# A change to a kernel

A Trainium2 kernel in raw Bass. Each change is traced through the code before it is run; then its result is given, and at the end why.

## The inputs

The reference program's inputs, by name, type and shape:

~~~text
L0_attn_x: float32 [8, 1024, 128]
L0_attn_proj_w: float32 [2, 128, 512]
L0_attn_proj_b: float32 [2, 512]
L0_attn_reto_w: float32 [2, 128, 128]
L0_attn_reto_b: float32 [2, 128]
L0_attn_ln1_g: float32 [2, 128]
L0_attn_ln1_b: float32 [2, 128]
L0_attn_ln2_g: float32 [2, 128]
L0_attn_ln2_b: float32 [2, 128]
L0_attn_ffn1_w: float32 [2, 128, 512]
L0_attn_ffn1_b: float32 [2, 512]
L0_attn_ffn2_w: float32 [2, 512, 128]
L0_attn_ffn2_b: float32 [2, 128]
L0_attn_lnf_g: float32 [128]
L0_attn_lnf_b: float32 [128]
L0_ffn_weights: float32 [128, 128]
L0_ffn_scale: float32 [128]
L0_ffn_bias: float32 [128]
~~~

## The kernel

This version passes the check below. Parts that the changes do not touch are left out, as marked.

~~~python
from contextlib import ExitStack
import numpy as np
import concourse.bass as bass
from concourse import mybir
P = 128
BATCH, LENGTH, WIDTH = 8, 1024, 128
HEADS, LAYERS, HIDDEN = 16, 2, 512
DH = WIDTH // HEADS
STREAMS = 2
TILES = BATCH // STREAMS
GROUP = TILES * P
STEPS = LENGTH // P
CHUNK = 32
CHUNKS = P // CHUNK
QUAD = 4
OUTS = 4
HC = HIDDEN // P
EPS = 1e-5
CLIP = 100.0
# ... lines 20 to 23 left out
DEPTH = [HALF - c % (CHUNKS // HALVES) * CHUNK for c in range(CHUNKS)]
S_AT = [QUAD * sum(DEPTH[:c]) for c in range(CHUNKS)]
S_HALF = QUAD * sum(DEPTH) // HALVES
COL_G1, COL_B1, COL_G2, COL_B2 = 0, 2, 4, 6
COL_PB = 8
COL_F1B = COL_PB + LAYERS * OUTS
COLS = COL_F1B + LAYERS * HC
ROW_RB, ROW_F2B, ROW_LG, ROW_LB, ROW_SC, ROW_BI = 0, 2, 4, 5, 6, 7
ROWS = 8
C_DQ, C_DK, C_SM, C_BM, C_ID, C_CM = 0, P, 2 * P, 3 * P, 4 * P, 5 * P
C_JM = C_CM + S_HALF
CONSTS = C_JM + QUAD
# ... lines 36 to 39 left out
class Turn:
    def __init__(self, i, c):
        self.i, self.c = i, c
    def after(self, n):
        return Turn(self.i, self.c + n)
    @property
    def stream(self):
        return self.c % STREAMS
    @property
    def layer(self):
        return (self.c // STREAMS) % LAYERS
    def count(self, per, k=0):
        return self.i * (PHASES * per) + (per * self.c + k)
    def past(self, n=1):
        return not isinstance(self.i, int) or PHASES * self.i + self.c >= n
    def past_groups(self, n=1):
        return not isinstance(self.i, int) or self.group(1) >= n
    @property
    def last_time(self):
        return isinstance(self.i, int) and PHASES * self.i + self.c >= PHASES * (STEPS - 1)
    @property
    def final(self):
        return isinstance(self.i, int) and PHASES * self.i + self.c == PHASES * STEPS - 1
    def group(self, per, k=0):
        return self.i * (STREAMS * per) + (per * (self.c // PHASES * STREAMS + self.stream) + k)
    def step(self, per, k=0):
        return self.i * per + (per * (self.c // PHASES) + k)
def retention_ffn(nc, x, columns, rows, consts, proj_w, reto_w, ffn1_w, ffn2_w, sign_w, out):
    x_v = x.rearrange("(s j) (t p) d -> s t p j d", s=STREAMS, p=P)
    out_v = out.rearrange("(s j) (t p) d -> s t p j d", s=STREAMS, p=P)
    with ExitStack() as ctx:
# ... lines 71 to 74 left out
        def sem(name):
            return ctx.enter_context(nc.semaphore(name))
        col = sb("col", [P, COLS])
        row = sb("row", [P, ROWS, WIDTH])
        con = sb("con", [P, CONSTS])
        wp = sb("wp", [P, LAYERS, OUTS * P])
        wp_g = sb("wp_g", [P, LAYERS, OUTS * P])
        wp_h = sb("wp_h", [P, LAYERS, OUTS * P], F32R)
        wp_l = sb("wp_l", [P, LAYERS, OUTS * P], F32R)
        w1 = sb("w1", [P, LAYERS, HIDDEN])
        w1_g = sb("w1_g", [P, LAYERS, HIDDEN])
        w1_h = sb("w1_h", [P, LAYERS, HIDDEN], F32R)
        w1_l = sb("w1_l", [P, LAYERS, HIDDEN], F32R)
        w2 = sb("w2", [P, LAYERS, HC, WIDTH])
        wo_in = sb("wo_in", [P, LAYERS, WIDTH])
        wo = sb("wo", [P, LAYERS, WIDTH])
        ws_in = sb("ws_in", [P, WIDTH])
        ws_ge = sb("ws_ge", [P, WIDTH])
        ws = sb("ws", [P, WIDTH])
        pbias = sb("pbias", [P, LAYERS * OUTS])
        hbias = sb("hbias", [P, LAYERS])
        f1bias = sb("f1bias", [P, LAYERS * HC])
        xin = [sb(f"xin{s}", [P, TILES, WIDTH]) for s in range(STREAMS)]
        X = [sb(f"X{s}", [P, TILES, WIDTH]) for s in range(STREAMS)]
        XO = [sb(f"XO{s}", [P, TILES, WIDTH]) for s in range(STREAMS)]
        XRB = [sb(f"XRB{s}", [P, TILES, WIDTH]) for s in range(STREAMS)]
        OUT = [sb(f"OUT{s}", [P, TILES, WIDTH]) for s in range(STREAMS)]
# ... lines 102 to 106 left out
        vv2, vv3, vv4, rs2, rs3, rs4 = (sb(n, [P, TILES]) for n in ("vv2", "vv3", "vv4", "rs2", "rs3", "rs4"))
        power = sb("power", [P, TILES])
        Z1, Z2, Z4 = (sb(f"Z{n}", [P, TILES, WIDTH]) for n in (1, 2, 4))
        z1_h, z2_h, z1_l, z2_l = (sb(n, [P, GROUP], F32R) for n in ("z1_h", "z2_h", "z1_l", "z2_l"))
        z4_t = sb("z4_t", [P, GROUP])
        Y3, YG, YS, YB, YC = (sb(n, [P, TILES, WIDTH]) for n in ("Y3", "YG", "YS", "YB", "YC"))
        U3 = [sb(f"U3{s}", [P, TILES, WIDTH]) for s in range(STREAMS)]
        q_in, k_in, v_in, xo_in, th = (sb(n, [P, TILES, P]) for n in ("q_in", "k_in", "v_in", "xo_in", "th"))
        qd = sb("qd", [P, TILES, P])
        qx = sb("qx", [P, QUAD, TILES, P])
        kx = sb("kx", [P, TILES * CHUNKS, QUAD, CHUNK])
        kt = sb("kt", [P, TILES, WIDTH])
        vt = sb("vt", [P, TILES, WIDTH])
        vh = sb("vh", [P, TILES, WIDTH])
        vx = sb("vx", [P, TILES, CHUNKS, QUAD, CHUNK])
        S = [sb(f"S{n}", [P, HALVES * S_HALF]) for n in range(2)]
        gate = sb("gate", [P, TILES, P])
        gated = sb("gated", [P, TILES, P])
        state = sb("state", [P, LAYERS, STREAMS, TILES, WIDTH])
        state_sum = sb("state_sum", [P, TILES, WIDTH])
        half_state = sb("half_state", [P, TILES, WIDTH])
        hid = sb("hid", [P, HC, TILES, P])
        R = [bank(f"R{n}") for n in range(3)]
        RET = bank("RET")
# ... lines 131 to 143 stand in the diff
        ln2, z2_ok, z2_t, z2_hok, z2_lok = (sem(n) for n in ("ln2", "z2_ok", "z2_t", "z2_hok", "z2_lok"))
        projected, proj_out = sem("projected"), sem("proj_out")
        kt_ok, qd_ok, kx_act, kx_dve, qx_ok, x0_ok = (
            sem(n) for n in ("kt_ok", "qd_ok", "kx_act", "kx_dve", "qx_ok", "x0_ok"))
        tm_t, vt_ok, vh_ok, vx_ok = sem("tm_t"), sem("vt_ok"), sem("vh_ok"), sem("vx_ok")
        scored, masked, ret_done = sem("scored"), sem("masked"), sem("ret_done")
        half_summed, half_ok = sem("half_summed"), sem("half_ok")
        summed, sum_out, state_ok = sem("summed"), sem("sum_out"), sem("state_ok")
        gate_ok, gated_ok, reto_done, res1 = (sem(n) for n in ("gate_ok", "gated_ok", "reto_done", "res1"))
        xb1, xb2 = sem("xb1"), sem("xb2")
        ffn1_done, gelu_ok, ffn2_done, res2 = (sem(n) for n in ("ffn1_done", "gelu_ok", "ffn2_done", "res2"))
        ln3, y3_ok, yg_ok, u3_ok, ln4, z4_ok, z4_tt, z4_tok = (
            sem(n) for n in ("ln3", "y3_ok", "yg_ok", "u3_ok", "ln4", "z4_ok", "z4_tt", "z4_tok"))
# ... lines 157 to 164 stand in the diff
            return ap.unsqueeze(1).to_broadcast([P, TILES, ap.shape[-1]])
        def run(eng, play):
            play(Turn(0, -1), True, False, None, None, None)
            for c in range(PHASES):
                play(Turn(0, c), True, True, Turn(0, 2) if c == 3 else None, None, None)
            def turns(i, count):
                for c in range(PHASES):
                    play(Turn(i, c), c < count, True, *(
                        (None, Turn(i, -2), None), (Turn(i, -1), None, Turn(i, -2)),
                        (None, Turn(i, -1), None), (Turn(i, 2), None, Turn(i, -1)))[c])
            with eng.Fori(1, STEPS - 1) as i:
                turns(i, PHASES)
            last = STEPS - 1
            turns(last, PHASES - 1)
            play(Turn(last, PHASES), False, False, Turn(last, 3), Turn(last, 2), None)
            play(Turn(last, PHASES + 1), False, False, None, Turn(last, 3), Turn(last, 2))
            play(Turn(last, PHASES + 2), False, False, None, None, Turn(last, 3))
# ... lines 182 to 197 stand in the diff
                sp.wait_ge(xrb_ok, before.group(1, 1))
                for s in range(STREAMS):
                    sp.dma_start(xin[s][:, :, :], x_v[s, ahead:][i]).then_inc(x_in[s], 16)
            loads(0, 1)
            with sp.Fori(0, STEPS - 2) as i:
                loads(i, 2)
                sp.wait_ge(out_ok, Turn(i, STREAMS - 1).group(1, 1))
                for s in reversed(range(STREAMS)):
                    sp.dma_start(out_v[s, i], OUT[s][:, :, :]).then_inc(stored[s], 16)
            for t in range(STEPS - 2, STEPS):
                for s in range(STREAMS):
                    sp.wait_ge(out_ok, Turn(t, s).group(1, 1))
                    sp.dma_start(out_v[s, t], OUT[s][:, :, :]).then_inc(stored[s], 16)
            for s in range(STREAMS):
                sp.wait_ge(stored[s], 16 * (STEPS + 1))
        @block.tensor
        def _(pe):
            def high_passes(dst, w_h, w_l, z_h):
                nc.tensor.matmul(dst, w_h, z_h, start=True, stop=False)
                nc.tensor.matmul(dst, w_l, z_h, start=False, stop=False)
            def low_pass(dst, w_h, z_l):
                return nc.tensor.matmul(dst, w_h, z_l, start=False, stop=True)
            def transposes(dst, src, tiles=range(TILES)):
                for t in tiles:
                    last = nc.tensor.transpose(dst[:, t * P:(t + 1) * P], src[:, t, :], ident)
                return last
            def z1_transposes(r):
                pe.wait_ge(z1_ok, r.count(1, 1))
                if r.past():
                    pe.wait_ge(z1_lok, r.count(1, 0))
                if r.past(3):
                    pe.wait_ge(gelu_ok, r.count(HC, -HC))
                transposes(F[1], Z1).then_inc(z1_t, 1)
            def project(r, n):
                if n == 0:
                    pe.wait_ge(z1_hok, r.count(1, 1))
                    if r.past():
                        pe.wait_ge(masked, r.count(HALVES * TILES, -1))
                elif n == OUTS - 1:
                    pe.wait_ge(proj_out, r.count(OUTS, 1))
                w = slice(n * P, (n + 1) * P)
                high_passes(R[n % 3][:, :], wp_h[:, r.layer, w], wp_l[:, r.layer, w], z1_h[:, :])
                if n == 0:
                    pe.wait_ge(z1_lok, r.count(1, 1))
                low_pass(R[n % 3][:, :], wp_h[:, r.layer, w], z1_l[:, :]).then_inc(projected, 1)
            def play(s, has_r, has_f, fin, lst, tail):
                r, f = s.after(1), s
                st, ly, fly = r.stream, r.layer, f.layer
                def by_token():
                    pe.wait_ge(proj_out, r.count(OUTS, 2))
                    transposes(R[1], k_in).then_inc(tm_t, 1)
                    pe.wait_ge(proj_out, r.count(OUTS, 3))
# ... lines 250 to 257 left out
                def ffn1(parts):
                    w = [slice(n * P, (n + 1) * P) for n in range(HC)]
                    for n in parts:
                        if n == 0:
                            pe.wait_ge(z2_hok, f.count(1, 1))
                            pe.wait_ge(z1_lok, f.count(1, 2) if has_r else f.count(1, 1))
                        if n >= 2:
                            pe.wait_ge(gelu_ok, f.count(HC, n - 1))
# ... lines 266 to 268 left out
                    for n in parts:
                        low_pass(F[n % 2][:, :], w1_h[:, fly, w[n]], z2_l[:, :]).then_inc(ffn1_done, 1)
                def whole_sums():
                    pe.wait_ge(kt_ok, r.count(1, 1))
                    pe.wait_ge(vt_ok, r.count(1, 1))
                    for t in range(TILES):
                        mm = nc.tensor.matmul(R[2][:, t * P:(t + 1) * P], kt[:, t, :], vt[:, t, :],
                                              start=True, stop=True, skip_group_check=True)
                    mm.then_inc(summed, 1)
                def half_sums():
                    pe.wait_ge(vh_ok, r.count(1, 1))
                    if tail is not None:
                        pe.wait_ge(ys_ok, tail.group(1, 1))
                    elif r.past():
                        pe.wait_ge(res1, r.count(2, 0))
                    for t in range(TILES):
                        mm = nc.tensor.matmul(M[:, t * P:(t + 1) * P], kt[:, t, :], vh[:, t, :],
                                              start=True, stop=True, skip_group_check=True)
                    mm.then_inc(half_summed, 1)
                def z4_transposes():
                    pe.wait_ge(z4_ok, tail.group(1, 1))
# ... lines 290 to 295 left out
                def last_product():
                    pe.wait_ge(z4_tok, tail.group(1, 1))
                    for t in range(TILES):
                        mm = nc.tensor.matmul(M[:, t * P:(t + 1) * P], z4_t[:, t * P:(t + 1) * P], ws[:, :],
                                              start=True, stop=True, skip_group_check=True)
                    mm.then_inc(signed, 1)
                def scores(t, halves=range(HALVES)):
                    for h in halves:
# ... lines 304 to 315 left out
                        for c in range(h * CHUNKS // HALVES, (h + 1) * CHUNKS // HALVES):
                            at, w = S_AT[c] - h * S_HALF, DEPTH[c]
                            mm = nc.tensor.matmul(
# ... lines 319 to 321 left out
                        mm.then_inc(scored, 1)
                def retention(t):
# ... lines 324 to 332 left out
                    dst = M if t == TILES - 1 else RET
# ... lines 334 to 337 left out
                    for c in range(CHUNKS):
                        w = DEPTH[c]
                        for g in range(QUAD):
                            at = S_AT[c] + g * w
                            mm = nc.tensor.matmul(
# ... lines 343 to 345 left out
                    mm.then_inc(ret_done, 1)
                def ffn2(t):
                    if t == 0:
                        pe.wait_ge(gelu_ok, f.count(HC, HC))
                        pe.wait_ge(z2_lok, f.count(1, 1))
                    for c in range(HC):
                        mm = nc.tensor.matmul(F2[:, t * P:(t + 1) * P], hid[:, c, t, :], w2[:, fly, c, :],
                                              start=(c == 0), stop=(c == HC - 1), skip_group_check=True)
                    if t == TILES - 1:
                        mm.then_inc(ffn2_done, 1)
                def output_projection():
                    for h, dst in enumerate((RET, M)):
                        pe.wait_ge(gated_ok, r.count(2, h + 1))
                        for t in range(h * PAIR, (h + 1) * PAIR):
                            mm = nc.tensor.matmul(dst[:, t * P:(t + 1) * P], gated[:, t, :], wo[:, ly, :],
                                                  start=True, stop=True, skip_group_check=True)
                        mm.then_inc(reto_done, 1)
# ... lines 363 to 372 left out
                if has_r:
                    whole_sums()
                if has_f:
                    z2_transposes()
                if has_r:
                    half_sums()
                if has_f:
                    ffn1([0, 1])
                if has_r:
                    scores(0, [0])
                if has_f:
                    ffn1([2])
                    ffn1([3])
                if has_r:
                    scores(0, [1])
                    scores(1, [0])
                if has_f:
                    for t in range(TILES):
                        ffn2(t)
                if has_r:
                    scores(1, [1])
                    retention(0)
                    scores(2)
                    retention(1)
                    scores(3)
                    if not r.final:
                        z1_transposes(r.after(1))
                    retention(2)
                    if not r.final:
# ... lines 402 to 420 stand in the diff
            def high_part(dst, src):
                return nc.scalar.activation(dst, src, ACT.Copy)
            def z1_high(r):
                act.wait_ge(z1_t, r.count(1, 1))
                if r.past():
                    act.wait_ge(projected, r.count(OUTS, 0))
                high_part(z1_h[:, :], F[1][:, :]).then_inc(z1_hok, 1)
            def by_tile(ap):
                return ap.rearrange("p (t n) -> p t n", t=TILES)
            def projection(r, n):
                act.wait_ge(projected, r.count(OUTS, n + 1))
                at = r.layer * OUTS + n
                src = by_tile(R[n % 3][:, :])
                ins = nc.scalar.activation((q_in, k_in, v_in, xo_in)[n][:, :, :], src, IDENTITY,
                                           bias=pbias[:, at:at + 1])
                if n == 3:
                    ins = nc.scalar.activation(th[:, :, :], src, ACT.Tanh, scale=0.5,
                                               bias=hbias[:, r.layer:r.layer + 1])
                ins.then_inc(proj_out, 1)
            def queries(r, quadrants):
                if 0 in quadrants:
                    act.wait_ge(proj_out, r.count(OUTS, 1))
                    if r.past():
                        act.wait_ge(scored, r.count(HALVES * TILES, 0))
                for g in quadrants:
                    rows_g = slice(g * CHUNK, (g + 1) * CHUNK)
                    ins = nc.scalar.copy(qx[rows_g, g, :, :], q_in[rows_g, :, :])
                if g == QUAD - 1:
                    ins.then_inc(qx_ok, 1)
            def play(s, has_r, has_f, fin, lst, tail):
                r, f = s.after(1), s
                fly = f.layer
                def keys(j):
                    if j == KX_DVE:
                        act.wait_ge(proj_out, r.count(OUTS, 2))
# ... lines 456 to 459 left out
                def values():
                    act.wait_ge(tm_t, r.count(2, 2))
                    nc.scalar.activation(vt[:, :, :], by_tile(R[2][:, :]), ACT.Copy).then_inc(vt_ok, 1)
                    act.wait_ge(vt_ok, r.count(1, 1))
                    nc.scalar.activation(vh[0:HALF, :, :], vt[0:HALF, :, :], ACT.Copy).then_inc(vh_ok, 1)
# ... lines 465 to 475 left out
                def z2_high():
                    act.wait_ge(z2_t, f.count(1, 1))
                    if f.past():
                        act.wait_ge(ffn1_done, f.count(HC, 0))
                    high_part(z2_h[:, :], F2[:, :]).then_inc(z2_hok, 1)
                def gelu(n):
                    act.wait_ge(ffn1_done, f.count(HC, n + 1))
                    if n == 0 and f.past():
                        act.wait_ge(ffn2_done, f.count(1, 0))
                    nc.scalar.activation(hid[:, n, :, :], by_tile(F[n % 2][:, :]), ACT.Gelu,
                                         bias=f1bias[:, fly * HC + n:fly * HC + n + 1]).then_inc(gelu_ok, 1)
                def last_transposed():
                    act.wait_ge(z4_tt, tail.group(1, 1))
                    nc.scalar.activation(z4_t[:, :], M[:, :], ACT.Copy).then_inc(z4_tok, 1)
                if has_r:
# ... lines 491 to 493 left out
                if tail is not None:
                    last_transposed()
                if has_r:
                    values()
                    projection(r, 3)
                if has_f:
                    z2_high()
                if has_r:
                    for j in range(KX_DVE, QUAD):
                        keys(j)
                if has_f:
                    for n in range(HC):
                        gelu(n)
                if has_r:
                    for c in range(CHUNKS):
                        spread_values(c)
                    if not r.final:
# ... lines 511 to 521 stand in the diff
            def statistics(src, st, mv, chain, value, rows=None, at=None):
                for h in range(TILES // PAIR):
                    if rows is not None:
                        dve.wait_ge(rows, at(h + 1))
                    for t in range(h * PAIR, (h + 1) * PAIR):
                        ins = nc.vector.bn_stats(st[:, t, :], src[:, t, :])
                    ins.then_inc(chain, 1)
                for h in range(TILES // PAIR):
                    dve.wait_ge(chain, value(h + 1))
                    nc.vector.memset(idle[:, h:h + 1], 0.0)
                    for t in range(h * PAIR, (h + 1) * PAIR):
                        ins = nc.vector.bn_aggr(mv[:, t, :], st[:, t, :])
                ins.then_inc(chain, 1)
                dve.wait_ge(chain, value(3))
            def normalise(dst, src, mv, rs, tiles=range(TILES)):
                for t in tiles:
                    ins = nc.vector.tensor_scalar(dst[:, t, :], src[:, t, :], mv[:, t, 0:1], rs[:, t:t + 1],
                                                  ALU.subtract, ALU.mult)
                return ins
            def shifted(dst, mv):
                return nc.vector.tensor_scalar(dst, mv[:, :, 1], EPS, None, ALU.add)
            def first_norm(r):
                st = r.stream
                if r.layer == 0:
                    dve.wait_ge(x_in[st], r.step(16, 16))
                    statistics(xin[st], st1, mv1, ln1, lambda k: r.count(4, k))
                    shifted(vv1[:, X0_PART, :], mv1)
                    nc.vector.tensor_scalar(vv1[:, 0, :], mv1[:, :, 1], 1.0 + EPS, EPS * EPS,
                                            ALU.mult, ALU.add).then_inc(ln1, 1)
# ... lines 551 to 560 left out
            def input_normalise(r):
                if r.layer == 0:
                    dve.wait_ge(rs0_ok, r.group(1, 1))
                    normalise(X[r.stream], xin[r.stream], mv1, rs1[:, X0_PART, :]).then_inc(x0_ok, 1)
            def low_part(r, dst, src, high, sem_h, sem_l):
                dve.wait_ge(sem_h, r.count(1, 1))
                nc.vector.tensor_tensor(dst[:, :], src[:, :], high[:, :].bitcast(F32), ALU.subtract).then_inc(sem_l, 1)
            def by_tile(ap):
                return ap.rearrange("p (t n) -> p t n", t=TILES)
            def play(s, has_r, has_f, fin, lst, tail):
                r, f = s.after(1), s
                st, ly, fst = r.stream, r.layer, f.stream
                def add_retention():
                    dve.wait_ge(xb1, f.count(1, 1))
                    for h, src in enumerate((RET, M)):
                        dve.wait_ge(reto_done, f.count(2, h + 1))
                        pair = slice(h * PAIR, (h + 1) * PAIR)
                        nc.vector.tensor_tensor(X[fst][:, pair, :], by_tile(src[:, :])[:, pair, :], X[fst][:, pair, :],
                                                ALU.add).then_inc(res1, 1)
# ... lines 580 to 588 left out
                def add_feed_forward():
                    dve.wait_ge(ffn2_done, f.count(1, 1))
                    dve.wait_ge(xb2, f.count(1, 1))
                    dst = XO if f.layer == LAYERS - 1 else X
                    nc.vector.tensor_tensor(dst[fst][:, :, :], by_tile(F2[:, :]), X[fst][:, :, :],
                                            ALU.add).then_inc(res2, 1)
                def decayed_queries():
                    dve.wait_ge(proj_out, r.count(OUTS, 1))
                    if r.past():
                        dve.wait_ge(ret_done, r.count(TILES, 0))
                    nc.vector.tensor_tensor(qd[:, :, :], q_in[:, :, :], over_tiles(con[:, C_DQ:C_DQ + P]),
                                            ALU.mult).then_inc(qd_ok, 1)
                def keys_by_token():
# ... lines 602 to 604 left out
                    nc.vector.tensor_tensor(kt[:, :, :], by_tile(R[1][:, :]), over_tiles(con[:, C_DK:C_DK + P]),
                                            ALU.mult).then_inc(kt_ok, 1)
                def keys(j):
                    if j == 0:
                        dve.wait_ge(proj_out, r.count(OUTS, 2))
# ... lines 610 to 615 left out
                def gates():
                    dve.wait_ge(proj_out, r.count(OUTS, 4))
                    if r.past():
                        dve.wait_ge(gated_ok, r.count(2, 0))
                    nc.vector.scalar_tensor_tensor(out=gate[:, :, :], in0=th[:, :, :], scalar=1.0, in1=xo_in[:, :, :],
                                                   op0=ALU.add, op1=ALU.mult).then_inc(gate_ok, 1)
                def half_sums():
# ... lines 623 to 625 left out
                    nc.vector.tensor_tensor(half_state[:, :, :], by_tile(M[:, :]), over_tiles(con[:, C_BM:C_BM + P]),
                                            ALU.mult).then_inc(half_ok, 1)
                def whole_sums():
# ... lines 629 to 631 left out
                    nc.vector.tensor_tensor(state_sum[:, :, :], by_tile(R[2][:, :]), state[:, ly, st, :, :],
                                            ALU.add).then_inc(sum_out, 1)
                def mask(t):
                    if t >= 2 or r.past():
                        dve.wait_ge(ret_done, r.count(TILES, t - 1))
                    for h in range(HALVES):
                        n = HALVES * t + h
                        dve.wait_ge(scored, r.count(HALVES * TILES, n + 1))
                        nc.vector.tensor_tensor(S[t % 2][:, h * S_HALF:(h + 1) * S_HALF], R[n % 3][:, 0:S_HALF],
                                                con[:, C_CM:C_CM + S_HALF], ALU.mult).then_inc(masked, 1)
                def apply_gates():
# ... lines 643 to 647 left out
                    nc.vector.tensor_tensor(gated[:, first, :], by_tile(RET[:, :])[:, first, :], gate[:, first, :],
                                            ALU.mult).then_inc(gated_ok, 1)
                    dve.wait_ge(ret_done, r.count(TILES, TILES))
                    nc.vector.tensor_tensor(gated[:, last, :], by_tile(M[:, :])[:, last, :], gate[:, last, :],
                                            ALU.mult).then_inc(gated_ok, 1)
                def final_norm():
                    dve.wait_ge(res2, fin.count(1, 1))
                    statistics(XO[fin.stream], st3, mv3, ln3, lambda k: fin.group(4, k))
                    shifted(vv3[:, :], mv3).then_inc(ln3, 1)
                def final_normalise():
                    dve.wait_ge(rs3_ok, fin.group(1, 1))
                    if fin.past_groups():
                        dve.wait_ge(yg_ok, fin.group(1, 0))
                    normalise(Y3, XO[fin.stream], mv3, rs3).then_inc(y3_ok, 1)
                def last_norm():
                    dve.wait_ge(u3_ok, lst.group(1, 1))
                    statistics(U3[lst.stream], st4, mv4, ln4, lambda k: lst.group(4, k))
                    shifted(vv4[:, :], mv4).then_inc(ln4, 1)
                def last_normalise():
                    dve.wait_ge(rs4_ok, lst.group(1, 1))
                    normalise(Z4, U3[lst.stream], mv4, rs4).then_inc(z4_ok, 1)
                def scale_last():
# ... lines 670 to 675 stand in the diff
                if has_r:
                    keys_by_token()
                if has_f:
                    second_normalise()
                if tail is not None:
                    scale_last()
                if has_r:
                    decayed_queries()
                    for j in range(KX_DVE):
                        keys(j)
                if has_f:
                    low_part(f, z2_l, F2, z2_h, z2_hok, z2_lok)
                if has_r:
# ... lines 689 to 692 left out
                if fin is not None:
                    final_norm()
                if lst is not None:
                    last_norm()
                if has_r:
                    mask(0)
                if fin is not None:
                    final_normalise()
                if has_f:
                    add_feed_forward()
                if has_r:
                    mask(1)
                    if not r.final:
                        first_norm(r.after(1))
                    mask(2)
                    if not r.final:
                        first_normalise(r.after(1))
                    mask(3)
                    if not r.final:
                        dve.wait_ge(projected, r.count(OUTS, OUTS))
                        low_part(r.after(1), z1_l, F[1], z1_h, z1_hok, z1_lok)
                    apply_gates()
                if lst is not None:
# ... lines 716 to 746 stand in the diff
            def add_row(dst, a, n, op=ALU.add):
                return nc.gpsimd.tensor_tensor(dst[:, :, :], a[:, :, :], over_tiles(row[:, n, :]), op)
            def inverse_root(dst, src, ready, value, done):
                pool.wait_ge(ready, value)
                nc.gpsimd.tensor_tensor(dst, src, power[:, 0:dst.shape[1]], ALU.pow).then_inc(done, 1)
            def carry_wait():
                nc.gpsimd.tensor_tensor(held[:, :], power[:, 0:1], power[:, 0:1], ALU.mult)
            def input_copy(r):
                st = r.stream
                pool.wait_ge(x_in[st], r.step(16, 16))
                if r.past_groups(STREAMS):
                    pool.wait_ge(u3_ok, r.group(1, -1))
                add_row(XRB[st], xin[st], ROW_LB).then_inc(xrb_ok, 1)
            def first_root(r):
                inverse_root(rs1[:, 0, :], vv1[:, 0, :], ln1, r.count(4, 4), rs1_ok)
                if r.layer == 0:
                    inverse_root(rs1[:, X0_PART, :], vv1[:, X0_PART, :], ln1, r.count(4, 4), rs0_ok)
            def first_bias(r):
                if r.layer == 0:
                    pool.wait_ge(x0_ok, r.group(1, 1))
                else:
                    pool.wait_ge(z1_ok, r.count(1, 1))
                add_row(X[r.stream], X[r.stream], ROW_RB + r.layer).then_inc(xb1, 1)
            def play(s, has_r, has_f, fin, lst, tail):
                r, f = s.after(1), s
                st, ly = r.stream, r.layer
                def residual_input():
                    pool.wait_ge(y3_ok, fin.group(1, 1))
                    add_row(YG, Y3, ROW_LG, ALU.mult).then_inc(yg_ok, 1)
                    pool.wait_ge(yg_ok, fin.group(1, 1))
                    pool.wait_ge(xrb_ok, fin.group(1, 1))
                    nc.gpsimd.tensor_tensor(U3[fin.stream][:, :, :], YG[:, :, :], XRB[fin.stream][:, :, :],
                                            ALU.add).then_inc(u3_ok, 1)
                def output():
                    pool.wait_ge(ys_ok, tail.group(1, 1))
                    add_row(YB, YS, ROW_BI).then_inc(yb_ok, 1)
                    pool.wait_ge(yb_ok, tail.group(1, 1))
                    carry_wait()
                    nc.gpsimd.tensor_scalar(YC[:, :, :], YB[:, :, :], CLIP, -CLIP, ALU.min, ALU.max).then_inc(yc_ok, 1)
                    pool.wait_ge(yc_ok, tail.group(1, 1))
                    pool.wait_ge(stored[tail.stream], tail.step(16, 16))
                    nc.gpsimd.tensor_tensor(OUT[tail.stream][:, :, :], YC[:, :, :], U3[tail.stream][:, :, :],
                                            ALU.add).then_inc(out_ok, 1)
                if has_f:
                    for h in range(TILES // PAIR):
                        pair = slice(h * PAIR, (h + 1) * PAIR)
# ... lines 793 to 804 stand in the diff
                if fin is not None and not fin.last_time:
                    input_copy(fin.after(2))
                if has_r:
                    first_bias(r)
                    pool.wait_ge(sum_out, r.count(1, 1))
# ... lines 810 to 827 stand in the diff
    gamma = 1.0 - 2.0 ** (-5.0 - head.astype(np.float64))
    n = np.arange(P)
    con = np.zeros((P, CONSTS), np.float64)
    con[:, C_DQ:C_DQ + P] = gamma[:, None] ** n[None, :]
    con[:, C_DK:C_DK + P] = gamma[None, :] ** -n[:, None].astype(np.float64)
    con[:, C_BM:C_BM + P] = head[:, None] == head[None, :]
    con[:, C_SM:C_SM + P] = con[:, C_BM:C_BM + P] * gamma[:, None] ** P
    con[:, C_ID:C_ID + P] = np.eye(P)
    j, m = n // CHUNK, n % CHUNK
    decay = []
    for c in range(CHUNKS // HALVES):
        lag = np.arange(DEPTH[c])[None, :] - m[:, None]
        for g in range(QUAD):
            decay.append((lag >= 0) * gamma[(QUAD * g + j) * DH][:, None] ** np.maximum(lag, 0))
    con[:, C_CM:C_CM + S_HALF] = np.concatenate(decay, axis=1)
    con[:, C_JM:C_JM + QUAD] = (head[:, None] % QUAD) == np.arange(QUAD)[None, :]
    return con.astype(np.float32)
def kernel(**inputs):
# ... lines 846 to 850 left out
    columns = np.concatenate([by_partition(a["L0_attn_" + n]) for n in (
# ... lines 852 to 854 left out
    arrays = {
        "x": a["L0_attn_x"], "columns": columns, "rows": rows, "consts": constants(),
# ... lines 857 to 867 left out
~~~

## The check

Each version is built for the chip and then run in the instruction-level simulator with its race detector on. The run must end, and the outputs must be finite and agree with the reference within bounds. A version can fail by a data race, a semaphore race, a deadlock, NaN or inf, wrong values, a read of memory that it has not written, or a refusal by the build. The simulator fills memory that was never written with NaN and refuses most reads of bytes that still belong to an earlier tile. The race detector takes semaphore waits and drains, with what follows from them, as order. Queue order serves between TensorE's matmuls and transposes, except in the row-tile case below; on another engine it does not order a compute instruction's write after an earlier compute instruction's read, whatever the distance. It also counts as data races, when nothing orders them, two engines on one PSUM bank and 32-partition quadrant, reads included; two matmuls from different row tiles of one tiling mode into one bank and quadrant; and two Pool instructions in which different Q7 cores both read or both write the same 16 partitions, the cores being counted from each operand's start partition. A wait on an engine's compute instruction covers its earlier compute instructions. Most reads of SBUF or PSUM bytes last written under another tensor's name are refused, padding included.

## Change 1, to the kernel above

~~~diff
--- before.py
+++ after.py
@@ -131,13 +131,14 @@
         M = bank("M")
         F = [bank(f"F{n}") for n in range(2)]
         F2 = bank("F2")
-        params = sem("params")
+        first_params, params = sem("first_params"), sem("params")
         x_in = [sem(f"x_in{s}") for s in range(STREAMS)]
         stored = [sem(f"stored{s}") for s in range(STREAMS)]
         zeroed = sem("zeroed")
         prep = sem("prep")
         prep_pe = sem("prep_pe")
         prep_act = sem("prep_act")
+        prep_dve = sem("prep_dve")
         rs0_ok = sem("rs0_ok")
         rs1_ok, rs2_ok, rs3_ok, rs4_ok = (sem(f"rs{n}_ok") for n in range(1, 5))
         ln1, z1_ok, z1_t, z1_hok, z1_lok = (sem(n) for n in ("ln1", "z1_ok", "z1_t", "z1_hok", "z1_lok"))
@@ -157,8 +158,9 @@
         signed, ys_ok, yb_ok, yc_ok, out_ok, xrb_ok = (
             sem(n) for n in ("signed", "ys_ok", "yb_ok", "yc_ok", "out_ok", "xrb_ok"))
         ident = con[:, C_ID:C_ID + P]
-        PARAMS_IN = 16 * 8
-        PREP = 14
+        FIRST_PARAMS_IN = 16 * 3
+        PARAMS_IN = 16 * 5
+        PREP_W, PREP_B, PREP = 1, 3, 12
         IDENTITY = ACT.Identity
         KX_DVE = 2
         def over_tiles(ap):
@@ -182,16 +184,12 @@
         block = ctx.enter_context(nc.Block())
         @block.sync
         def _(sp):
-            for s in range(STREAMS):
-                sp.dma_start(xin[s][:, :, :], x_v[s, 0]).then_inc(x_in[s], 16)
-            sp.dma_start(col[:, :], columns).then_inc(params, 16)
+            sp.dma_start(xin[0][:, :, :], x_v[0, 0]).then_inc(x_in[0], 16)
+            sp.dma_start(con[:, :], consts).then_inc(first_params, 16)
+            sp.dma_start(wo_in[:, :, :], reto_w.rearrange("l p n -> p l n")).then_inc(params, 16)
+            sp.dma_start(ws_in[:, :], sign_w).then_inc(params, 16)
             sp.dma_start(row[:, :, :], rows.partition_broadcast(P)).then_inc(params, 16)
-            sp.dma_start(con[:, :], consts).then_inc(params, 16)
-            sp.dma_start(wp[:, :, :], proj_w.rearrange("l p n -> p l n")).then_inc(params, 16)
-            sp.dma_start(w1[:, :, :], ffn1_w.rearrange("l p n -> p l n")).then_inc(params, 16)
-            sp.dma_start(wo_in[:, :, :], reto_w.rearrange("l p n -> p l n")).then_inc(params, 16)
-            sp.dma_start(w2[:, :, :, :], ffn2_w.rearrange("l (c p) n -> p l c n", p=P)).then_inc(params, 16)
-            sp.dma_start(ws_in[:, :], sign_w).then_inc(params, 16)
+            sp.dma_start(xin[1][:, :, :], x_v[1, 0]).then_inc(x_in[1], 16)
             def loads(i, ahead):
                 before = Turn(i, PHASES * (ahead - 1) + STREAMS - 1)
                 sp.wait_ge(x0_ok, before.group(1, 1))
@@ -402,19 +400,24 @@
                         project(r.after(1), 0)
                     retention(3)
                     output_projection()
-            pe.wait_ge(params, PARAMS_IN)
-            for n in range(LAYERS * OUTS):
-                nc.tensor.matmul(F[0][:, n:n + 1], wp[:, n // OUTS, n % OUTS * P:(n % OUTS + 1) * P],
-                                 col[:, COL_B1 + n // OUTS:COL_B1 + n // OUTS + 1],
-                                 start=True, stop=True, skip_group_check=True)
-            for n in range(LAYERS * HC):
-                mm = nc.tensor.matmul(F[0][:, 16 + n:17 + n], w1[:, n // HC, n % HC * P:(n % HC + 1) * P],
-                                      col[:, COL_B2 + n // HC:COL_B2 + n // HC + 1],
-                                      start=True, stop=True, skip_group_check=True)
+            def bias(at, w, c):
+                return nc.tensor.matmul(F[0][:, at:at + 1], w, col[:, c:c + 1],
+                                        start=True, stop=True, skip_group_check=True)
+            pe.wait_ge(first_params, FIRST_PARAMS_IN)
+            for n in range(OUTS):
+                mm = bias(n, wp[:, 0, n * P:(n + 1) * P], COL_B1)
             mm.then_inc(prep_pe, 1)
             z1_transposes(Turn(0, 0))
+            pe.wait_ge(prep, PREP_W)
+            project(Turn(0, 0), 0)
+            pe.wait_ge(params, PARAMS_IN)
+            pe.wait_ge(prep, PREP_B)
+            for n in range(OUTS, LAYERS * OUTS):
+                bias(n, wp[:, n // OUTS, n % OUTS * P:(n % OUTS + 1) * P], COL_B1 + n // OUTS)
+            for n in range(LAYERS * HC):
+                mm = bias(LAYERS * OUTS + n, w1[:, n // HC, n % HC * P:(n % HC + 1) * P], COL_B2 + n // HC)
+            mm.then_inc(prep_pe, 1)
             pe.wait_ge(prep, PREP)
-            project(Turn(0, 0), 0)
             run(pe, play)
         @block.scalar
         def _(act):
@@ -511,11 +514,26 @@
                         z1_high(r.after(1))
                         projection(r.after(1), 0)
                         queries(r.after(1), range(QUAD - 1))
+            act.dma_start(wp[:, :, :], proj_w.rearrange("l p n -> p l n")).then_inc(first_params, 16)
+            act.dma_start(col[:, :], columns).then_inc(first_params, 16)
+            act.dma_start(w1[:, :, :], ffn1_w.rearrange("l p n -> p l n")).then_inc(params, 16)
+            act.dma_start(w2[:, :, :, :], ffn2_w.rearrange("l (c p) n -> p l c n", p=P)).then_inc(params, 16)
             z1_high(Turn(0, 0))
-            act.wait_ge(prep, PREP)
+            act.wait_ge(prep, PREP_B)
             projection(Turn(0, 0), 0)
             act.wait_ge(zeroed, 1)
             queries(Turn(0, 0), range(QUAD - 1))
+            act.wait_ge(params, PARAMS_IN)
+            nc.scalar.activation(wp_g[:, 1, :], wp[:, 1, :], ACT.Copy, scale=col[:, COL_G1 + 1:COL_G1 + 2]).then_inc(prep_act, 1)
+            for n in range(LAYERS):
+                nc.scalar.activation(w1_g[:, n, :], w1[:, n, :], ACT.Copy,
+                                     scale=col[:, COL_G2 + n:COL_G2 + n + 1]).then_inc(prep_act, 1)
+            act.wait_ge(prep_act, 3)
+            high_part(wp_h[:, 1, :], wp_g[:, 1, :]).then_inc(prep_act, 1)
+            for n in range(LAYERS):
+                high_part(w1_h[:, n, :], w1_g[:, n, :]).then_inc(prep_act, 1)
+            act.wait_ge(prep, PREP)
+            act.wait_ge(zeroed, 2)
             run(act, play)
         @block.vector
         def _(dve):
@@ -670,6 +688,39 @@
                     dve.wait_ge(signed, tail.group(1, 1))
                     nc.vector.tensor_tensor(YS[:, :, :], by_tile(M[:, :]), over_tiles(row[:, ROW_SC, :]),
                                             ALU.mult).then_inc(ys_ok, 1)
+                def add_row(dst, a, n, op=ALU.add):
+                    return nc.vector.tensor_tensor(dst[:, :, :], a[:, :, :], over_tiles(row[:, n, :]), op)
+                def residual_input():
+                    dve.wait_ge(y3_ok, fin.group(1, 1))
+                    add_row(YG, Y3, ROW_LG, ALU.mult).then_inc(yg_ok, 1)
+                    dve.wait_ge(yg_ok, fin.group(1, 1))
+                    dve.wait_ge(xrb_ok, fin.group(1, 1))
+                    nc.vector.tensor_tensor(U3[fin.stream][:, :, :], YG[:, :, :], XRB[fin.stream][:, :, :],
+                                            ALU.add).then_inc(u3_ok, 1)
+                def output():
+                    dve.wait_ge(ys_ok, tail.group(1, 1))
+                    add_row(YB, YS, ROW_BI).then_inc(yb_ok, 1)
+                    dve.wait_ge(yb_ok, tail.group(1, 1))
+                    nc.vector.tensor_scalar(YC[:, :, :], YB[:, :, :], CLIP, -CLIP, ALU.min, ALU.max).then_inc(yc_ok, 1)
+                    dve.wait_ge(yc_ok, tail.group(1, 1))
+                    dve.wait_ge(stored[tail.stream], tail.step(16, 16))
+                    nc.vector.tensor_tensor(OUT[tail.stream][:, :, :], YC[:, :, :], U3[tail.stream][:, :, :],
+                                            ALU.add).then_inc(out_ok, 1)
+                if not has_f:
+                    if fin is not None:
+                        final_norm()
+                        final_normalise()
+                        residual_input()
+                    if lst is not None:
+                        last_norm()
+                    if tail is not None:
+                        scale_last()
+                    if lst is not None:
+                        last_normalise()
+                    if tail is not None:
+                        output()
+                    if not has_r:
+                        return
                 if has_f:
                     add_retention()
                     second_norm()
@@ -716,31 +767,39 @@
                     last_normalise()
             first_norm(Turn(0, 0))
             first_normalise(Turn(0, 0))
+            dve.wait_ge(first_params, FIRST_PARAMS_IN)
+            nc.vector.tensor_scalar(wp_g[:, 0, :], wp[:, 0, :], col[:, COL_G1:COL_G1 + 1], None,
+                                    ALU.mult).then_inc(prep_dve, 1)
+            dve.wait_ge(prep_dve, 1)
+            nc.vector.tensor_copy(wp_h[:, 0, :], wp_g[:, 0, :]).then_inc(prep_dve, 1)
+            dve.wait_ge(prep_dve, 2)
+            def weights_low(dst, w_g, w_h, n):
+                return nc.vector.tensor_tensor(dst[:, n, :], w_g[:, n, :], w_h[:, n, :].bitcast(F32), ALU.subtract)
+            weights_low(wp_l, wp_g, wp_h, 0).then_inc(prep, 1)
+            dve.wait_ge(prep_pe, 1)
+            nc.vector.tensor_tensor(pbias[:, 0:OUTS], F[0][:, 0:OUTS], col[:, COL_PB:COL_PB + OUTS],
+                                    ALU.add).then_inc(prep, 1)
+            dve.wait_ge(prep, 2)
+            nc.vector.tensor_scalar(hbias[:, 0:1], pbias[:, OUTS - 1:OUTS], 0.5, None, ALU.mult).then_inc(prep, 1)
+            low_part(Turn(0, 0), z1_l, F[1], z1_h, z1_hok, z1_lok)
             dve.wait_ge(params, PARAMS_IN)
-            for w, g, w_g in ((wp, COL_G1, wp_g), (w1, COL_G2, w1_g)):
-                for n in range(LAYERS):
-                    nc.vector.tensor_scalar(w_g[:, n, :], w[:, n, :], col[:, g + n:g + n + 1], None,
-                                            ALU.mult).then_inc(prep, 1)
-            dve.wait_ge(prep, 4)
-            nc.vector.tensor_copy(wp_h[:, :, :], wp_g[:, :, :]).then_inc(prep, 1)
-            nc.vector.tensor_copy(w1_h[:, :, :], w1_g[:, :, :]).then_inc(prep, 1)
-            dve.wait_ge(prep, 6)
-            nc.vector.tensor_tensor(wp_l[:, :, :], wp_g[:, :, :], wp_h[:, :, :].bitcast(F32), ALU.subtract).then_inc(prep, 1)
-            nc.vector.tensor_tensor(w1_l[:, :, :], w1_g[:, :, :], w1_h[:, :, :].bitcast(F32), ALU.subtract).then_inc(prep, 1)
             nc.vector.tensor_scalar(wo[:, :, :], wo_in[:, :, :], 0.5, None, ALU.mult).then_inc(prep, 1)
             nc.vector.tensor_scalar(ws_ge[:, :], ws_in[:, :], 0.0, 2.0, ALU.is_ge, ALU.mult).then_inc(prep, 1)
-            dve.wait_ge(prep, 10)
+            dve.wait_ge(prep, 5)
             nc.vector.tensor_scalar(ws[:, :], ws_ge[:, :], -1.0, None, ALU.add).then_inc(prep, 1)
-            dve.wait_ge(prep_pe, 1)
-            nc.vector.tensor_tensor(pbias[:, :], F[0][:, 0:LAYERS * OUTS], col[:, COL_PB:COL_PB + LAYERS * OUTS],
+            dve.wait_ge(prep_act, 4)
+            weights_low(wp_l, wp_g, wp_h, 1).then_inc(prep, 1)
+            for n in range(LAYERS):
+                dve.wait_ge(prep_act, 5 + n)
+                weights_low(w1_l, w1_g, w1_h, n).then_inc(prep, 1)
+            dve.wait_ge(prep_pe, 2)
+            nc.vector.tensor_tensor(pbias[:, OUTS:], F[0][:, OUTS:LAYERS * OUTS], col[:, COL_PB + OUTS:COL_F1B],
                                     ALU.add).then_inc(prep, 1)
-            nc.vector.tensor_tensor(f1bias[:, :], F[0][:, 16:16 + LAYERS * HC], col[:, COL_F1B:COL_F1B + LAYERS * HC],
-                                    ALU.add).then_inc(prep, 1)
-            dve.wait_ge(prep, 13)
-            nc.vector.tensor_scalar(hbias[:, :], pbias[:, :].rearrange("p (l o) -> p l o", o=OUTS)[:, :, OUTS - 1],
-                                    0.5, None, ALU.mult).then_inc(prep, 1)
-            low_part(Turn(0, 0), z1_l, F[1], z1_h, z1_hok, z1_lok)
-            dve.wait_ge(zeroed, 1)
+            nc.vector.tensor_tensor(f1bias[:, :], F[0][:, LAYERS * OUTS:LAYERS * (OUTS + HC)],
+                                    col[:, COL_F1B:COL_F1B + LAYERS * HC], ALU.add).then_inc(prep, 1)
+            dve.wait_ge(prep, 11)
+            nc.vector.tensor_scalar(hbias[:, 1:2], pbias[:, 2 * OUTS - 1:2 * OUTS], 0.5, None, ALU.mult).then_inc(prep, 1)
+            dve.wait_ge(zeroed, 2)
             run(dve, play)
         @block.gpsimd
         def _(pool):
@@ -793,12 +852,13 @@
                         inverse_root(rs2[:, pair], vv2[:, pair], ln2, f.count(4, 4), rs2_ok)
                     pool.wait_ge(z2_ok, f.count(2, 2))
                     add_row(X[f.stream], X[f.stream], ROW_F2B + f.layer).then_inc(xb2, 1)
-                if tail is not None:
+                if tail is not None and has_f:
                     output()
                 if lst is not None:
                     inverse_root(rs4[:, :], vv4[:, :], ln4, lst.group(4, 4), rs4_ok)
                 if fin is not None:
                     inverse_root(rs3[:, :], vv3[:, :], ln3, fin.group(4, 4), rs3_ok)
+                if fin is not None and has_f:
                     residual_input()
                 if has_r and not r.final:
                     first_root(r.after(1))
@@ -810,18 +870,18 @@
                     pool.wait_ge(ret_done, r.count(TILES, TILES))
                     nc.gpsimd.tensor_tensor(state[:, ly, st, :, :], state_sum[:, :, :],
                                             over_tiles(con[:, C_SM:C_SM + P]), ALU.mult).then_inc(state_ok, 1)
+            nc.gpsimd.memset(power[:, :], -0.5)
+            nc.gpsimd.memset(qx[:, :, :, :], 0.0).then_inc(zeroed, 1)
+            pool.wait_ge(zeroed, 1)
+            first_root(Turn(0, 0))
+            nc.gpsimd.memset(state[:, :, :, :, :], 0.0)
+            nc.gpsimd.memset(vh[:, :, :], 0.0)
+            nc.gpsimd.memset(vx[:, :, :, :, :], 0.0).then_inc(zeroed, 1)
             for s in range(STREAMS):
                 nc.gpsimd.memset(OUT[s][:, :, :], 0.0).then_inc(stored[s], 16)
-            nc.gpsimd.memset(power[:, :], -0.5)
-            nc.gpsimd.memset(state[:, :, :, :, :], 0.0)
-            nc.gpsimd.memset(qx[:, :, :, :], 0.0)
-            nc.gpsimd.memset(vh[:, :, :], 0.0)
-            nc.gpsimd.memset(vx[:, :, :, :, :], 0.0).then_inc(zeroed, 1)
-            pool.wait_ge(zeroed, 1)
             pool.wait_ge(params, PARAMS_IN)
             for st in range(STREAMS):
                 input_copy(Turn(0, st))
-            first_root(Turn(0, 0))
             run(pool, play)
 def constants():
     head = np.arange(P) // DH
~~~

### Trace

1. The hunks, in order.
- Semaphores: `params` is split into `first_params` and `params`, and `prep_dve` is added.
- Constants: `FIRST_PARAMS_IN` = 48, `PARAMS_IN` = 80, `PREP_W, PREP_B, PREP` = 1, 3, 12.
- SP: loads `xin[0]`, `con`, `wo_in`, `ws_in`, `row`, `xin[1]`.
- PE prologue: biases go into `F[0]` in two batches, with `project(Turn(0, 0), 0)` between them.
- ACT prologue: four DMAs (`wp`, `col`, `w1`, `w2`), then scaling of `wp_g` layer 1 and `w1_g`, and the high parts, counted on `prep_act`.
- DVE `play`: gains `add_row`, `residual_input`, `output` and a branch `if not has_f`, which returns when `has_r` is also false.
- DVE prologue: weights and biases in two stages, touching `prep`, `pbias`, `hbias`, `f1bias`.
- Pool `play`: `output` and `residual_input` now run only with `has_f`.
- Pool prologue: memsets are reordered, `zeroed` reaches 2, and `first_root` moves earlier.

2. Do the load counts add up? `first_params` gets 16 each from `con` (SP), `wp` and `col` (ACT), which makes 48. `params` gets `wo_in`, `ws_in`, `row`, `w1`, `w2`, which makes 80. Each wait asks for the full total, so no partial DMA count can satisfy it early. Both constants agree.

3. Does `prep` reach its values? The DVE increments run: `wp_l` layer 0 is 1, `pbias[:, 0:OUTS]` 2, `hbias[:, 0:1]` 3, `wo` 4, `ws_ge` 5, `ws` 6, `wp_l` layer 1 is 7, `w1_l` 8 and 9, `pbias[:, OUTS:]` 10, `f1bias` 11, `hbias[:, 1:2]` 12. `wait_ge(prep, 5)` follows `ws_ge`, and `wait_ge(prep, 11)` follows both bias writes. `PREP_W` covers `wp_h` and `wp_l` of layer 0. The total is 12, as `PREP` says.

4. PE writes `F[0]` twice and DVE reads it in between: is the bank shared without order? The first batch ends with `prep_pe` = 1, which DVE awaits before reading columns 0 to 3. PE then waits `prep` >= 3, after that read, before it writes columns 4 to 15. DVE waits `prep_pe` >= 2 before its second reads. `F[1]` and `R[0]` are other banks. Both directions have a wait, as the Trainium skill's PSUM page demands per bank and quadrant.

5. ACT reads `wp` and `col` after waiting only `params` 80. Are those bytes loaded? `act.wait_ge(prep, PREP_B)` came earlier, and DVE raised `prep` to 3 only after `dve.wait_ge(first_params, FIRST_PARAMS_IN)`. The order follows through DVE. ACT's own read of `wp_g` is behind `act.wait_ge(prep_act, 3)`, and DVE's reads are behind `prep_act` 4, 5 and 6. The `pbias` column that ACT reads is disjoint from the columns DVE writes later.

6. Can the prologue lock up? DVE `first_norm` raises `ln1` to 4. Pool needs only its own `zeroed` 1 before `first_root`, so `rs1_ok` comes. DVE normalises and PE transposes once `con` is in. ACT's `z1_high` follows, while DVE passes `prep_pe` 1 and reaches `low_part`, giving `z1_lok`; PE finishes `project`. Then the second stage runs: ACT gives `prep_act` 6, PE gives `prep_pe` 2, DVE gives `prep` 12. No circle appears.

7. `zeroed`: 1 follows `power` and `qx`; 2 follows `state`, `vh`, `vx`. ACT takes 1 before `queries` and 2 before `run`; DVE takes 2 before `run`. Pool alone increments it. The `OUT` memsets now come after, and still give `stored` its first 16 for pool's own first `output`.

8. Which turns reach the new DVE branch? `play(Turn(0, -1), True, False, None, None, None)` has no fin, lst or tail, so the branch does nothing and does not return. Every turn in the loop has `has_f` True, so a middle trip skips it, and pool keeps its old work there. At the end `turns(last, PHASES - 1)` still has `has_f` True. Three closing turns remain:
- c = 4: fin = Turn(7, 3), lst = Turn(7, 2), no tail.
- c = 5: lst = Turn(7, 3), tail = Turn(7, 2).
- c = 6: tail = Turn(7, 3).

9. Turn c = 4 has fin and lst together. Does pool's order fit DVE's new order? DVE now runs `final_norm()`, `final_normalise()`, `residual_input()`, and only then `last_norm()`. `final_normalise` begins with `dve.wait_ge(rs3_ok, fin.group(1, 1))`; for Turn(7, 3) that is 14 + 1 + 1 = 16. Fifteen earlier groups leave `rs3_ok` at 15.

Pool in the same turn skips `output` and meets `if lst is not None: inverse_root(rs4[:, :], vv4[:, :], ln4, lst.group(4, 4), rs4_ok)` first. Only after it comes the `rs3` line for fin. Its `pool.wait_ge(ready, value)` asks for `ln4` >= 7·8 + 0 + 4 = 60.

10. Who brings `ln4` to 60? Only `last_norm`: `statistics` increments the chain three times (two pairs and the aggregate) and `shifted` once, so 4 per group. Up to Turn(7, -1), that is 14 groups, it stands at 56. Turn c = 3 has lst None, so group Turn(7, 2) gets its `last_norm` only in turn c = 4, on DVE, behind `final_normalise`. DVE waits for `rs3_ok` 16, which pool issues after passing `ln4` 60; pool waits for `ln4` 60, which DVE issues after passing `rs3_ok` 16.

11. Could another engine or an earlier issue break the circle? `rs3_ok` is incremented only by pool's `inverse_root` for fin, and `ln4` only by DVE. Each wait stands in its engine's in-order stream, so nothing behind it starts. Before the change DVE's body had `final_norm`, `last_norm`, then `final_normalise`, which gave `ln4` before asking for `rs3_ok`; the new branch loses that order.

12. The remaining places, briefly. In c = 5 DVE runs `last_norm`, `scale_last`, `last_normalise`, `output`; pool has only `rs4`, so no circle forms there. DVE's `YG` write in c = 4 needs pool's last read of `YG`, but it sits behind the stuck wait. `row` is covered by `params` on DVE.

13. Weighing: the prologue counts and its PSUM hand-overs close on printed waits, and no race was found before the closing turns. The circle of steps 9 and 10 depends on no timing; every schedule meets it in the first closing turn, before the last results are stored. SP then waits on `out_ok` for ever. The forecast is a deadlock between DVE and Pool over `rs3_ok` and `ln4`.

Verdict before the run: it deadlocks (chance of passing: 2 in 100).

### Result

The version deadlocked.

~~~text
DeadlockException: Deadlock detected!
simulate(): machine quiescent with 10 timeline(s) still parked — deadlock:
  Core 0: DVE waits for PL, PL waits for DVE.
  The program has branches, so an instruction said to be still to come may never run.
  Core 0: DVE is stuck at I-5196 (EventSemaphore, just before kernel.py:556): rs3_ok (Sem114) is 15 and must be >= 16. PL I-5592 (TensorTensor, kernel.py:810) would add 1, but comes 1 instruction after I-5590, where PL is stuck.
  Core 0: PL is stuck at I-5590 (TensorTensor, kernel.py:810): ln4 (Sem160) is 56 and must be >= 60. DVE I-5208 (BNStats, kernel.py:545) would add 1, but comes 9 instructions after I-5196, where DVE is stuck; 7 more instructions would add to it.
  Core 0: ACT is stuck at I-3527 (Activation, kernel.py:492): z4_tt (Sem162) is 14 and must be >= 15. PE I-2738 (Matmult, kernel.py:220) would add 1, but comes 4 instructions after I-2734, where PE is stuck; 1 more instruction would add to it.
  Core 0: SP is stuck at I-103 (DMACopy, kernel.py:208): out_ok (Sem168) is 14 and must be >= 15. DVE I-5254 (TensorTensor, kernel.py:707) would add 1, but comes 42 instructions after I-5196, where DVE is stuck; 1 more instruction would add t
~~~

## Trying a fix

Steps 9 and 10 found this circle: DVE is stuck with `rs3_ok` 15 of 16, PL with `ln4` 56 of 60. In the branch `if not has_f`, `last_norm()` must come before `final_normalise()`, as in the ordinary turns; that repair leaves Pool's order alone.

~~~diff
--- before.py
+++ after.py
@@ -710,8 +710,9 @@
                     if fin is not None:
                         final_norm()
+                    if lst is not None:
+                        last_norm()
+                    if fin is not None:
                         final_normalise()
                         residual_input()
-                    if lst is not None:
-                        last_norm()
                     if tail is not None:
                         scale_last()
~~~

`last_norm()` needs only `u3_ok` 15, which Pool gives in the turn before, so `ln4` reaches 60 and Pool passes to `rs3_ok` 16. That wait also covers Pool's last uses of `YG`, `YB`, `YC` and `U3[1]` before DVE writes them. No count changes. What remains is a fault in the closing turns that the deadlock hid, or wrong values; the printed waits show neither. Chance of passing: 90 in 100.

The patched version passed the check.

The run confirms that the order cures the circle and that the closing turns and the outputs pass; the patched version was not run on a chip. No order beyond the need is added. In the first closing turn `final_normalise()` and `residual_input()` now stand behind `last_norm()`, which gives up the order that the change chose there. By the code, Pool's `rs3` line ahead of its `rs4` line would also break the circle.

## Why change 1 failed

The rule is from code and message: waits in two in-order streams must not each stand before what the other needs. Before the change, DVE's body ran `last_norm` ahead of `final_normalise` in this turn too, so `ln4` rose before `rs3_ok` was asked for, and Pool's order did no harm. A chip would hang too (not run): the Trainium skill's page "Debugging Trainium Hangs" lists unsatisfiable semaphore waits as a cause of hangs.

The trace in hindsight. The forecast was right, by the real cause. Steps 9, 10 and 11 decided it, and they hold. The increments of `ln4` still to come, one named and "7 more", are the two last groups of four.

Step 6's "DVE normalises" rests on `first_normalise`, whose lines are likely among those left out, and the group arithmetic takes PHASES as four, which no printed line defines. The run settles step 6 as to locking up: it got through the prologue to the first closing turn. Step 12's view that no circle forms at c = 5 is borne out by the patched version. So is step 12's remark that DVE's `YG` write sat behind the stuck wait: once that wait passes, no race shows there.

To carry over. When a branch for closing turns reorders work on one engine, compare its wait order with that of every engine it exchanges semaphores with, in each turn that takes the branch, and above all where two items coincide that never meet in the loop.
